# A change to a kernel

A Trainium2 kernel in raw Bass. Each change is traced through the code before it is run; then its result is given, and at the end why.

## The kernel

This version passes the check below. Parts that the changes do not touch are left out, as marked.

~~~python
import concourse.bass as bass
from concourse import mybir
from contextlib import ExitStack
def vit_tower_kernel(nc, xt, w_tok, tok_b, cls_tok, w1t, w2t, bb2, quant, w_in_t, g_in, w_out_t, g_out,
                     h_res, x_int, h_att, out):
    fp32, bf16, i16, i32 = mybir.dt.float32, mybir.dt.bfloat16, mybir.dt.int16, mybir.dt.int32
    ALU = mybir.AluOpType
    ACT = mybir.ActivationFunctionType
    AX = mybir.AxisListType
    B, N, D = out.shape
    HEADS, DH = 12, 64
    INNER = HEADS * DH
    KH = D // 2
    TOK = [(0, 128), (128, N - 128)]
    R1 = N - 128
    GRID = 14
    KC = 6
    HB = B // 2
    HID = g_out.shape[0]
    PACK = 6
    LN_EPS, RMS_EPS, Q_EPS = 1e-5, 1e-6, 1e-5
    SX1, ZX1, SW1, ZW1, SQ, ZQ, SK, ZK, SA, ZA, SV, ZV, SX2, ZX2, SW2, ZW2 = range(16)
    ctx = ExitStack()
    with ctx:
        def sb(name, shape, dt):
            return ctx.enter_context(nc.sbuf_tensor(name, shape, dt))
        def sem(name):
            return ctx.enter_context(nc.semaphore(name))
        def wait(eng, s, value):
            if isinstance(value, int) and value <= 0:
                return
            eng.wait_ge(s, value)
        def wait_apart(eng, s, value):
            wait(eng, s, value)
            if not isinstance(value, int):
                eng.sem_inc(s_apart[eng.engine], 1)
        psum = ctx.enter_context(nc.psum_tensor("psum", [128, 8, 512], fp32))
# ... lines 38 to 41 left out
        inv = sb("inv", [128, 16], fp32)
# ... lines 43 to 48 left out
        F_Q, F_K, F_V, F_EXP, F_O, F_Y = range(6)
        tokb = sb("tokb", [128, D], fp32)
# ... lines 51 to 53 left out
        clsb = sb("clsb", [B, D], fp32)
        wraw = sb("wraw", [128, KC, 5, D], fp32)
        weff = sb("weff", [128, 4, KC, D], fp32)
        wmix = sb("wmix", [128, 2, 2, D], fp32)
        xring = sb("xring", [128, PACK, KC * 128], fp32)
        hb = sb("hb", [128, PACK, D], fp32)
        hp = sb("hp", [128, PACK, D], fp32)
        st = sb("st", [128, PACK, 6], fp32)
        mv = sb("mv", [128, PACK, 2], fp32)
        ve = sb("ve", [128, PACK], fp32)
        rstd = sb("rstd", [128, PACK], fp32)
        rs = sb("rs", [128, PACK], fp32)
        xi = sb("xi", [128, PACK, D], i16)
        xb = sb("xb", [128, PACK, D], bf16)
        stage = wraw[:, :, :, :].rearrange("p a b c -> p (a b c)")
        stage_i = sb("stage_i", [128, 2 * 3 * INNER], i16)
        w1b = sb("w1b", [KH, 2, 3 * INNER], bf16)
# ... lines 71 to 100 left out
        s_weff0 = sem("weff_step")
        s_weffe = sem("weff_edge_step")
        s_stage_in = sem("stage_loaded")
        s_stage_free = sem("stage_used")
# ... lines 105 to 107 left out
        s_emb = sem("embedding_summed")
        s_h = sem("h_ready")
        s_st = sem("stats_ready")
        s_mv = sem("mean_var_ready")
        s_ve = sem("var_eps_ready")
        s_rstd = sem("rstd_ready")
        s_rs = sem("rstd_over_s_ready")
        s_xi = sem("x_int16_ready")
        s_xb = sem("x_quantised")
        s_hp = sem("h_plus_bias_ready")
        s_st1 = sem("stage1_stored")
        s_xq = [sem(f"xq_loaded_{p}") for p in range(2)]
        s_hin = [sem(f"h_loaded_{p}") for p in range(2)]
        full = {k: sem(f"{k}_summed") for k in ("xt", "qk", "v", "o", "y")}
# ... lines 122 to 146 left out
        INSIDE, TOP, BOTTOM, LEFT, RIGHT = 4, 1, 7, 3, 5
        CORNERS = [(0, 2), (6, 8)]
        P_IN = GRID - 2
        N_PACKS = P_IN + 5
        LAST = P_IN + 4
        STORES = 16 * (2 * PACK * (N_PACKS - 1) + 2 * 5)
        CONST_STEPS = 19
        MIXED = (1, 4)
        def weight_of(cls, chunk):
            quadrants = [(2 * chunk + half) // 3 for half in range(2)]
            hy, hxs = quadrants[0] // 2, [q % 2 for q in quadrants]
            row, col = cls // 3, cls % 3
            by_row = int((row == 0 and hy == 0) or (row == 2 and hy == 1))
            if col == 2 and chunk in MIXED:
                return wmix[:, MIXED.index(chunk), by_row, :]
            by_col = int((col == 0 and 0 in hxs) or (col == 2 and 1 in hxs))
            return weff[:, 2 * by_row + by_col, chunk, :]
# ... lines 164 to 184 left out
        FOLDS = len(list(folds()))
        def pack_rows(s, last):
            return B if last and s == 2 else 128
        SLOTS = [[("v", 3, 0), ("o", 1, -1), ("xt", 0, 1)],
# ... lines 189 to 193 left out
        PIECES = [p for slot in SLOTS for p in slot]
        PER = {"xt": 1, "qk": 6, "v": 4, "o": 3, "y": 2}
        NP = len(PIECES)
        def exists(b, d):
            return not isinstance(b, int) or 0 <= b + d < B
        def nth(kind, k, image):
            return PER[kind] * image + k + 1
        def bank_of(par, n):
            return 6 + (NP * par + n) % 2
        def before(b, n):
            back, m = 0, n - 2
            while back < 3:
                if m < 0:
                    back, m = back + 1, m + NP
                bb = b - back
                kind, k, d = PIECES[m]
                if exists(bb, d) and not (isinstance(bb, int) and bb < -1):
                    return kind, nth(kind, k, bb + d)
                m -= 2
            return None
        ORD = [0, 2, 1, 3]
        def images():
            return [(-1, 1), (0, 0)], [(B - 1, (B - 1) % 2), (B, B % 2)]
        U1 = 6
        NT = B * N // 128
        RT = B * N - NT * 128
        NPAIR = NT // 2 + 1
        LAGS = 7
# ... lines 222 to 229 left out
        zi3 = sb("zi3", [128, 2, D], i16)
        zb3 = sb("zb3", [128, 2, D], bf16)
        zT3 = sb("zT3", [KH, 2, 2, 2, 128], bf16)
        silu = sb("silu", [128, 2, HID], fp32)
        yy = sb("yy", [128, 2, HID], fp32)
        ysq = sb("ysq", [128, HID], bf16)
        yg = sb("yg", [128, 2, 2, HID], fp32)
        yi3 = sb("yi3", [128, 2, HID], i16)
        yb3 = sb("yb3", [128, 2, HID], bf16)
        yT3 = sb("yT3", [128, 2, 4, 128], bf16)
        oo = sb("oo", [128, 2, 2, D], fp32)
        pt = sb("pt", [128, 2, 2, 8, 2], fp32)
        MS, RMS, MAX, T_, A127, INV, S_, F_ = range(8)
        def val(which, par, k, rows, n=None):
            return pt[0:rows, which, par, k, 0:n]
        def pair_of(t):
            def pair(lag):
                if not isinstance(t, int):
                    return 128, 2
                return (128, 2) if 0 <= t - lag < NPAIR - 1 else (RT, 1) if t - lag == NPAIR - 1 else None
            return pair
        def over_pairs(eng, step):
            first = (LAGS + 3) // 2 * 2
            for t in range(first):
                step(t, t % 2)
            whole = (NPAIR - 1 - first) // 2 * 2
            with eng.Fori(0, whole // 2) as i:
                for j in range(2):
                    step(2 * i + first + j, j)
            for t in range(first + whole, NPAIR + LAGS):
                step(t, t % 2)
        def pair_rows(dram, j, rows, n):
            return dram[bass.ds(j * 256, rows * n), :].rearrange("(a p) d -> p a d", p=rows)
        def loads_of(j, par):
            return 16 * ((j - par) // 2 + 1) if isinstance(j, int) else 8 * (j - par) + 16
        def over_images(eng, step):
            for b in range(-1, 3):
                step(b, b % 2)
            with eng.Fori(0, (B - 6) // 2) as i:
                step(2 * i + 3, 1)
                step(2 * i + 4, 0)
            for b in range(B - 3, B + 1):
                step(b, b % 2)
        def dst_rows(dram, y, x, half, along_x):
            t0 = 1 + y * GRID + x
            img = dram[half * HB:(half + 1) * HB, :, :]
            if along_x:
                return img[:, bass.ds(t0, 4), :]
            return img[:, t0:t0 + 3 * GRID + 1:GRID, :]
        @block.sync
        def _(sp):
            sp.dma_start(wraw[:, :, :, :], w_tok).then_inc(s_wraw, 16)
            sp.dma_start(sc[:, :], quant.partition_broadcast(128)).then_inc(s_quant, 16)
            for dst, src in ((tokb, tok_b), (bb2b, bb2), (ginb, g_in), (goutb, g_out)):
                sp.dma_start(dst[:, :], src.partition_broadcast(128)).then_inc(s_bias, 16)
            sp.dma_start(clsb[:, :], cls_tok.partition_broadcast(B)).then_inc(s_bias, 16)
            def load_pack(i, last=False):
                for s in range(2 if last else PACK):
                    wait_apart(sp, s_emb, PACK * i + s - PACK + 1)
                    sp.dma_start(xring[:, s, :], xt[bass.ds(PACK * i + s, 1), :, :]
                                 .rearrange("a p n -> p (a n)")).then_inc(s_x[s], 16)
            load_pack(0)
            with sp.Fori(1, P_IN) as i:
                load_pack(i)
            weights = [w1t, w2t, w_in_t, w_out_t]
            for n, i in enumerate(range(P_IN, LAST)):
                load_pack(i)
                wait_apart(sp, s_stage_free, n)
                if n == 0:
                    sp.wait_ge(s_weffe, FOLDS)
                    sp.wait_ge(s_weff0, 4)
                w = weights[n]
                sp.dma_start(stage[0:w.shape[0], 0:w.shape[1]], w).then_inc(s_stage_in, 16)
            load_pack(LAST, last=True)
            sp.wait_ge(s_st1, STORES)
            def load_xq(image, par):
                for t, (t0, r) in enumerate(TOK):
                    sp.dma_start(xq[0:r, par, t, :], x_int[bass.ds(image, 1), t0:t0 + r, :]
                                 .rearrange("a n d -> (a n) d")).then_inc(s_xq[par], 16)
            def image_step(b, par):
                nxt = 1 - par
                if exists(b, 2):
                    wait_apart(sp, full["xt"], b + 1)
                    load_xq(b + 2, par)
                if exists(b, 1):
                    wait_apart(sp, s_h2, 2 * b)
                    for t, (t0, r) in enumerate(TOK):
                        sp.dma_start(hin[0:r, nxt, t, :], h_res[bass.ds(b + 1, 1), t0:t0 + r, :]
                                     .rearrange("a n d -> (a n) d")).then_inc(s_hin[nxt], 16)
                if exists(b, -1) and not (isinstance(b, int) and b < 0):
                    wait_apart(sp, s_h2, 2 * b)
                    for t, (t0, r) in enumerate(TOK):
                        sp.dma_start(h_att_img[bass.ds(b - 1, 1), t0:t0 + r, :]
                                     .rearrange("a n d -> (a n) d"), h2[0:r, nxt, t, :])\
                          .then_inc(s_h2st[nxt], 16)
            load_xq(0, 0)
            over_images(sp, image_step)
            for p in range(2):
                sp.wait_ge(s_h2st[p], 32 * (B // 2))
            def pair_step(t, par):
                if at := pair_of(t)(0):
                    r, n = at
                    wait_apart(sp, s_t["zc"], t - 1)
                    sp.dma_start(tin[0:r, par, 0:n, :], pair_rows(h_att, t, r, n)).then_inc(s_t3[par], 16)
            over_pairs(sp, pair_step)
            for p in range(2):
                sp.wait_ge(s_t3o[p], loads_of(NPAIR - 1 - (NPAIR - 1 - p) % 2, p))
        @block.scalar
        def _(act):
            def store(i, y, x, half, s, along_x):
                for src, dram in ((hp, h_res), (xb, x_int)):
                    act.dma_start(dst_rows(dram, y, x, half, along_x),
                                  src[:, s, :]).then_inc(s_st1, 16)
            def store_pack(i, y, x, along_x):
                act.wait_ge(s_xb, i + 1)
                act.wait_ge(s_hp, i + 1)
                for s in range(PACK):
                    g, half = s // 2, s % 2
                    if along_x:
                        store(i, y, x + 4 * g, half, s, True)
                    else:
                        store(i, y + 4 * g, x, half, s, False)
            with act.Fori(0, P_IN) as i:
                store_pack(i, i + 1, 1, True)
            store_pack(P_IN, 0, 1, True)
            store_pack(P_IN + 1, GRID - 1, 1, True)
            store_pack(P_IN + 2, 1, 0, False)
            store_pack(P_IN + 3, 1, GRID - 1, False)
            act.wait_ge(s_xb, N_PACKS + 2)
            act.wait_ge(s_hp, N_PACKS + 2)
            corners = [(0, 0), (0, GRID - 1), (GRID - 1, 0), (GRID - 1, GRID - 1)]
            for src, dram in ((hp, h_res), (xb, x_int)):
                for c, (y, x) in enumerate(corners):
                    p0 = (c % 2) * B
                    act.dma_start(dram[:, 1 + y * GRID + x, :], src[p0:p0 + B, c // 2, :]).then_inc(s_st1, 16)
                act.dma_start(dram[:, 0, :], src[0:B, 2, :]).then_inc(s_st1, 16)
            def read_piece(b, par, n):
                kind, k, d = PIECES[n]
                if not exists(b, d) or (isinstance(b, int) and b + d < 0):
                    return
                im, bank = b + d, bank_of(par, n)
                act.wait_ge(full[kind], nth(kind, k, im))
                if kind == "xt":
                    wait(act, full["v"], 4 * im)
                    src = psum[0:KH, bank, :].bitcast(bf16)[:, 0:2 * (N + 1)]\
                        .rearrange("p (c n) -> p c n", c=2)[:, :, 0:N]
                    act.activation(xT[:, :, :], src, ACT.Copy).then_inc(evac[kind], 1)
                elif kind == "qk":
                    if k in (0, 3):
                        wait(act, s_qkb, 2 * im - 1 + k // 3)
                    act.activation(qki[:, 2 * k:2 * k + 2, :], psum[:, bank, 0:2 * N]
                                   .rearrange("p (c n) -> p c n", c=2), ACT.Copy,
                                   scale=fac[:, F_Q:F_Q + 1] if k < 3 else fac[:, F_K:F_K + 1])\
                       .then_inc(evac[kind], 1)
                elif kind == "v":
                    t, half = k // 2, k % 2
                    r, W = TOK[t][1], INNER // 2
                    if k == 0:
                        wait(act, s_vb, im)
                    act.activation(vi[0:r, t, half * W:(half + 1) * W], psum[0:r, bank, 0:W], ACT.Copy,
                                   scale=fac[0:r, F_V:F_V + 1]).then_inc(evac[kind], 1)
                elif kind == "y":
                    r = TOK[k][1]
                    wait(act, s_h2, 2 * im - 1 + k)
                    act.activation(att[0:r, k, :], psum[0:r, bank, 0:D], ACT.Copy,
                                   scale=fac[0:r, F_Y:F_Y + 1]).then_inc(evac[kind], 1)
                else:
                    if k == 0:
                        wait(act, s_ob, im)
                    act.activation(oi[:, 2 * k:2 * k + 2, :], psum[:, bank, 0:2 * N]
                                   .rearrange("p (c n) -> p c n", c=2), ACT.Copy,
                                   scale=fac[:, F_O:F_O + 1]).then_inc(evac[kind], 1)
            act.wait_ge(s_step, CONST_STEPS)
            def image_step(b, par):
                n = 0
                for u in range(U1):
                    U = U1 * b + u
                    if exists(b, 0):
                        r = TOK[u % 2][1]
                        act.wait_ge(s_scores, U + 1)
                        wait(act, s_pi, U - 1)
                        act.activation(ex[0:r, u % 2, :, :].rearrange("p (a h) n -> p a h n", a=2),
                                       psum[0:r, 2 * (u % 2):2 * (u % 2) + 2, 0:2 * N]
                                       .rearrange("p a (h n) -> p a h n", h=2), ACT.Exp,
                                       scale=fac[0:r, F_EXP:F_EXP + 1]).then_inc(s_exp, 1)
                    if exists(b, 0) and u >= 2 or exists(b, -1) and u < 2 and not (isinstance(b, int) and b < 0):
                        G = (3 * b + u // 2 - 1)
                        gp = (par + u // 2 + 1) % 2
                        t0, r = TOK[u % 2]
                        w = 128 if u % 2 == 0 else R1 + 1
                        act.wait_ge(s_pt, U - 1)
                        wait(act, full["o"], G - 1)
                        src = psum[:, 4 + u % 2, :].bitcast(bf16)[:, 0:8 * w]\
                            .rearrange("p (h c q) -> p h c q", h=4, c=2)[:, :, :, 0:r]
                        act.activation(pT[:, gp, :, :, t0:t0 + r], src, ACT.Copy).then_inc(s_ptr, 1)
                    for _ in SLOTS[u]:
                        read_piece(b, par, n)
                        n += 1
# ... lines 428 to 495 left out
        def _(pool):
            nc.gpsimd.memset(ident[:, :], 0.0).then_inc(s_stepp, 1)
            nc.gpsimd.memset(ones[:, :], 1.0).then_inc(s_stepp, 1)
            nc.gpsimd.memset(neg_half[:, :], -0.5).then_inc(s_stepp, 1)
            nc.gpsimd.memset(pb[:, :, :, :], 0.0).then_inc(s_stepp, 1)
            nc.gpsimd.memset(vi[:, :, :], 0.0).then_inc(s_stepp, 1)
            pool.wait_ge(s_stepp, 5)
            nc.gpsimd.affine_select(out=ident[:, :], in_=ident[:, :], compare_op=ALU.not_equal, fill=1.0,
                                    base=0, pattern=[[-1, 128]], channel_multiplier=1).then_inc(s_stepp, 1)
            pool.wait_ge(s_wraw, 16)
            for count, (dst, one, two) in enumerate(folds()):
                if two is None:
                    pool.wait_ge(s_weff0, 4)
                    nc.gpsimd.tensor_copy(dst, one).then_inc(s_weffe, 1)
                else:
                    nc.gpsimd.tensor_tensor(dst, one, two, ALU.add).then_inc(s_weffe, 1)
                pool.wait_ge(s_weffe, count + 1)
            pool.wait_ge(s_bias, 80)
            pool.wait_ge(s_step, CONST_STEPS)
            def pack_factors(i, k, s0, s1, r):
                wait_apart(pool, s_mv, k + 1)
                nc.gpsimd.tensor_scalar(ve[0:r, s0:s1], mv[0:r, s0:s1, 1], LN_EPS, None, ALU.add)\
                    .then_inc(s_ve, 1)
                wait_apart(pool, s_ve, k + 1)
                nc.gpsimd.tensor_tensor(rstd[0:r, s0:s1], ve[0:r, s0:s1], neg_half[0:r, s0:s1], ALU.pow)\
                    .then_inc(s_rstd, 1)
                wait_apart(pool, s_rstd, k + 1)
                nc.gpsimd.tensor_scalar(rs[0:r, s0:s1], rstd[0:r, s0:s1], inv[0:r, SX1:SX1 + 1], None, ALU.mult)\
                    .then_inc(s_rs, 1)
                nc.gpsimd.tensor_tensor(hp[0:r, s0:s1, :], hb[0:r, s0:s1, :],
                                        bb2b[0:r, :].unsqueeze(1).to_broadcast([r, s1 - s0, D]), ALU.add)\
                    .then_inc(s_hp, 1)
            def store_done(i):
                wait_apart(pool, s_st1, 16 * 2 * PACK * i)
            pack_factors(0, 0, 0, PACK, 128)
            with pool.Fori(1, P_IN + 4) as i:
                store_done(i)
                pack_factors(i, i, 0, PACK, 128)
            store_done(LAST)
            for s in range(3):
                pack_factors(LAST, LAST + s, s, s + 1, pack_rows(s, True))
            def hin_count(image, par):
                return 32 * ((image - par) // 2 + 1) if isinstance(image, int) else 16 * (image - par) + 32
            def h2_count(image, par):
                return 32 * ((image - par) // 2) if isinstance(image, int) else 16 * (image - par)
            def image_step(b, par):
                if exists(b, -1):
                    nxt = 1 - par
                    wait_apart(pool, s_hin[nxt], hin_count(b - 1, nxt))
                    if not isinstance(b, int) or b > 2:
                        wait_apart(pool, s_h2st[nxt], h2_count(b - 1, nxt))
                    for t, (_, r) in enumerate(TOK):
                        pool.wait_ge(evac["y"], 2 * b - 1 + t)
                        nc.gpsimd.tensor_tensor(h2[0:r, nxt, t, :], hin[0:r, nxt, t, :], att[0:r, t, :], ALU.add)\
                            .then_inc(s_h2, 1)
            over_images(pool, image_step)
            def pair_step(t, par):
                pair, oth, g = pair_of(t), 1 - par, nc.gpsimd
                if at := pair(4):
                    r, n = at
                    wait_apart(pool, s_t["square"], t - 3)
                    wait_apart(pool, s_t["y_factors"], t - 5)
                    g.tensor_scalar(val(1, par, MS, r, n), val(1, par, T_, r, n), 1.0 / HID, RMS_EPS,
                                    ALU.mult, ALU.add).then_inc(s_t["yms"], 1)
# ... lines 560 to 581 left out
        def _(dve):
# ... lines 583 to 590 left out
            def const(ins):
                ins.then_inc(s_step, 1)
                n[0] += 1
                dve.wait_ge(s_step, n[0])
# ... lines 595 to 599 left out
            def col(t, k):
                return t[:, k:k + 1]
# ... lines 602 to 616 left out
            const(v.memset(pt[...], 0.0))
            def clip(dst, src, s, r, which):
                return v.tensor_scalar(dst, src, lo[0:r, which:which + 1], hi[0:r, which:which + 1],
                                       ALU.max, ALU.min)
            def slot_stats(k, s, r, cls_row=False):
                if cls_row:
                    v.tensor_copy(hb[0:r, s, :], clsb[0:r, :]).then_inc(s_h, 1)
                else:
                    dve.wait_ge(s_emb, k + 1)
                    v.tensor_tensor(hb[0:r, s, :], psum[0:r, s, 0:D], tokb[0:r, :], ALU.add).then_inc(s_h, 1)
                dve.wait_ge(s_h, k + 1)
                v.bn_stats(st[0:r, s, :], hb[0:r, s, :]).then_inc(s_st, 1)
            def quantise(k, s0, s1, r):
                dve.wait_ge(s_rs, k + 1)
                for s in range(s0, s1):
                    ins = v.tensor_scalar(xi[0:r, s, :], hb[0:r, s, :], mv[0:r, s, 0:1], rs[0:r, s:s + 1],
                                          ALU.subtract, ALU.mult)
                ins.then_inc(s_xi, 1)
                dve.wait_ge(s_xi, k + 1)
            def pack_step(i):
                if not isinstance(i, int) or i > 0:
                    dve.wait_ge(s_hp, i)
                for s in range(PACK):
                    slot_stats(PACK * i + s, s, 128)
                wait_apart(dve, s_st, PACK * (i + 1))
                for s in range(PACK):
                    ins = v.bn_aggr(mv[:, s, :], st[:, s, :])
                ins.then_inc(s_mv, 1)
                quantise(i, 0, PACK, 128)
                wait(dve, s_st1, 16 * 2 * PACK * i)
                clip(xb[:, :, :], xi[:, :, :], None, 128, ZX1).then_inc(s_xb, 1)
            pack_step(0)
            with dve.Fori(1, P_IN) as i:
                pack_step(i)
            def quantise_weight(n, rows, cols, dst, scale, low, high):
                v.tensor_scalar(stage_i[0:rows, 0:cols], stage[0:rows, 0:cols], scale, None, ALU.mult)\
                    .then_inc(s_stage_free, 1)
                dve.wait_ge(s_stage_free, n + 1)
                v.tensor_scalar(dst, stage_i[0:rows, 0:cols], low, high, ALU.max, ALU.min).then_inc(s_wq, 1)
            def ternary_weight(n, k, rows, cols, dst):
                v.tensor_reduce(wsum[0:rows, k:k + 1], stage[0:rows, 0:cols], AX.X, ALU.add,
                                apply_absolute_value=True).then_inc(s_wsum, 1)
                dve.wait_ge(s_wmean, k + 1)
                v.tensor_scalar(wdeq[:, k:k + 1], psum[:, 7, k:k + 1], 1.0 / (rows * cols), Q_EPS,
                                ALU.mult, ALU.max).then_inc(s_wsc, 1)
                dve.wait_ge(s_wsc, 2 * k + 1)
                v.reciprocal(wsc[:, k:k + 1], wdeq[:, k:k + 1]).then_inc(s_wsc, 1)
                dve.wait_ge(s_wsc, 2 * k + 2)
                quantise_weight(n, rows, cols, dst, wsc[0:rows, k:k + 1], -1.0, 1.0)
            for n_w, i in enumerate(range(P_IN, LAST)):
                pack_step(i)
                dve.wait_ge(s_stage_in, 16 * (n_w + 1))
                if n_w == 0:
                    quantise_weight(0, KH, 6 * INNER, w1b[:, :, :].rearrange("p c n -> p (c n)"),
                                    inv[0:KH, SW1:SW1 + 1], lo[0:KH, ZW1:ZW1 + 1], hi[0:KH, ZW1:ZW1 + 1])
                elif n_w == 1:
                    quantise_weight(1, 128, KC * D, w2b[:, :, :].rearrange("p c n -> p (c n)"),
                                    inv[:, SW2:SW2 + 1], lo[:, ZW2:ZW2 + 1], hi[:, ZW2:ZW2 + 1])
                elif n_w == 2:
                    ternary_weight(2, 0, KH, 4 * HID, winb[:, :, :].rearrange("p c n -> p (c n)"))
                else:
                    ternary_weight(3, 1, 128, 4 * D, woutb[:, :, :].rearrange("p c n -> p (c n)"))
            dve.wait_ge(s_hp, LAST)
            dve.wait_ge(s_st1, 16 * 2 * PACK * LAST)
            for s in range(3):
                k, r = PACK * LAST + s, pack_rows(s, True)
                slot_stats(k, s, r, cls_row=(s == 2))
                dve.wait_ge(s_st, k + 1)
                v.bn_aggr(mv[0:r, s, :], st[0:r, s, :]).then_inc(s_mv, 1)
                quantise(LAST + s, s, s + 1, r)
                clip(xb[0:r, s, :], xi[0:r, s, :], None, r, ZX1).then_inc(s_xb, 1)
            def image_step(b, par):
                nxt = 1 - par
                for u in range(U1):
                    U = U1 * b + u
                    p, r = u % 2, TOK[u % 2][1]
                    if exists(b, 0):
                        dve.wait_ge(s_exp, U + 1)
                        v.tensor_reduce(zsum[0:r, p, :], ex[0:r, p, :, :], AX.X, ALU.add).then_inc(s_zsum, 1)
                    if exists(b, 0 if u else -1):
                        rb = TOK[1 - p][1]
                        dve.wait_ge(s_pi, U)
                        wait(dve, s_pt, U - 3)
                        clip(pb[0:rb, (u - 1) % 3, :, 0:N], pi[0:rb, 1 - p, :, 0:N], None, rb, ZA)\
                            .then_inc(s_pb, 1)
                    if exists(b, 0):
                        dve.wait_ge(s_zsum, U + 1)
                        v.reciprocal(zinv[0:r, p, :], zsum[0:r, p, :]).then_inc(s_zinv, 1)
                    if u == 1 and exists(b, 0):
                        dve.wait_ge(evac["v"], 4 * (b + 1))
                        wait(dve, full["o"], 3 * (b - 1))
                        clip(vb[:, par, :, :], vi[:, :, :], None, 128, ZV).then_inc(s_vb, 1)
                    if u == 3 and exists(b, -1) and not (isinstance(b, int) and b < 0):
                        dve.wait_ge(evac["o"], 3 * b)
                        wait(dve, full["y"], 2 * b - 2)
                        clip(ob[:, :, 0:N], oi[:, :, :], None, 128, ZX2).then_inc(s_ob, 1)
                    if u in (3, 4) and exists(b, 1):
                        half = 0 if u == 3 else 1
                        dve.wait_ge(evac["qk"], 6 * (b + 1) + 3 * (half + 1))
                        wait(dve, s_scores, 6 * b)
                        clip(qkb[:, nxt, 6 * half:6 * half + 6, 0:N], qki[:, 6 * half:6 * half + 6, :], None,
                             128, (ZQ, ZK)[half]).then_inc(s_qkb, 1)
                    if exists(b, 0):
                        dve.wait_ge(s_zinv, U + 1)
                        v.scalar_tensor_tensor(pi[0:r, p, :, 0:N], ex[0:r, p, :, :], inv[0:r, SA:SA + 1],
                                               zinv[0:r, p, :].unsqueeze(2).to_broadcast([r, 4, N]),
                                               ALU.mult, ALU.mult).then_inc(s_pi, 1)
            over_images(dve, image_step)
            def factors(which, x, t, j, par, r, n):
                step, done = s_t[x + "_step"], s_t[x + "_factors"]
                V = lambda k: val(which, par, k, r, n)
# ... lines 728 to 808 left out
        def _(pe):
            mm = nc.tensor.matmul
            def tile(s, cls, p0, r):
                for c in range(KC):
                    last = mm(psum[p0:p0 + r, s, 0:D], xring[:, s, c * 128 + p0:c * 128 + p0 + r],
                              weight_of(cls, c), start=(c == 0), stop=(c == KC - 1))
                return last
            def pack(i, cls):
                for s in range(PACK):
                    pe.wait_ge(s_x[s], 16 * (i + 1))
                    wait(pe, s_h, PACK * (i - 1) + s + 1)
                    tile(s, cls, 0, 128).then_inc(s_emb, 1)
            pe.wait_ge(s_weff0, 4)
            pack(0, INSIDE)
            with pe.Fori(1, P_IN) as i:
                pack(i, INSIDE)
            for n, cls in enumerate([TOP, BOTTOM, LEFT, RIGHT]):
                pe.wait_ge(s_weffe, FOLDS)
                pack(P_IN + n, cls)
                if n >= 2:
                    k = n - 2
                    rows = KH if k == 0 else 128
                    pe.wait_ge(s_wsum, k + 1)
                    mm(psum[:, 7, k:k + 1], ones[0:rows, :], wsum[0:rows, k:k + 1], start=True, stop=True)\
                        .then_inc(s_wmean, 1)
            for s, pair in enumerate(CORNERS):
                pe.wait_ge(s_x[s], 16 * N_PACKS)
                pe.wait_ge(s_h, PACK * (LAST - 1) + s + 1)
                for side, cls in enumerate(pair):
                    last = tile(s, cls, side * B, B)
                last.then_inc(s_emb, 1)
            pe.wait_ge(s_h, PACK * LAST + 3)
            pe.wait_ge(s_wq, 4)
            def product(b, par, n):
# ... lines 843 to 865 left out
                elif kind == "v":
                    t, half = k // 2, k % 2
                    t0, r = TOK[t]
                    W = INNER // 2
# ... lines 870 to 873 left out
                elif kind == "o":
                    G = 3 * im + k
# ... lines 876 to 892 left out
            def xq_count(image, par):
                return 32 * ((image - par) // 2 + 1) if isinstance(image, int) else 16 * (image - par) + 32
            def image_step(b, par):
                n = 0
                for u in range(U1):
                    U = U1 * b + u
                    if exists(b, 0) and u >= 2 or exists(b, -1) and u < 2 and not (isinstance(b, int) and b < 0):
                        r = TOK[u % 2][1]
                        w = 128 if u % 2 == 0 else R1 + 1
                        pe.wait_ge(s_pb, U - 1)
                        wait(pe, s_ptr, U - 3)
                        dst = psum[:, 4 + u % 2, :].bitcast(bf16)[:, 0:8 * w]\
                            .rearrange("p (h c q) -> p h c q", h=4, c=2)
                        for j in range(4):
                            for c in range(2):
                                last = nc.tensor.transpose(dst[:, j, c, 0:r],
                                                           pb[0:r, (u - 2) % 3, j, c * 128:(c + 1) * 128],
                                                           ident[0:r, 0:r])
                        last.then_inc(s_pt, 1)
                    product(b, par, n)
                    n += 1
                    if exists(b, 1 if u == 5 else 0):
                        w, ip = (u + 1) % U1, par if u < 5 else 1 - par
                        t0, r = TOK[w % 2]
                        if u == 5:
                            pe.wait_ge(s_qkb, 2 * b + 4)
                        wait(pe, s_exp, U)
                        for i in range(4):
                            head, po = 4 * (w // 2) + i, (i % 2) * DH
                            c = head // 2
                            last = mm(psum[0:r, 2 * (w % 2) + i % 2, (i // 2) * N:(i // 2 + 1) * N],
                                      qkb[po:po + DH, ip, c, t0:t0 + r], qkb[po:po + DH, ip, 6 + c, 0:N],
                                      start=True, stop=True)
                        last.then_inc(s_scores, 1)
                    for _ in SLOTS[u][1:]:
                        product(b, par, n)
                        n += 1
# ... lines 930 to 974 left out
def kernel(**inputs):
# ... lines 976 to 979 left out
    B, IMG, _, C = x.shape
    P, G = 16, 14
    D = inputs["L0_tok_W"].shape[1]
    v = x.reshape(B, G, 2, P // 2, G, 2, P // 2, C).transpose(0, 1, 4, 2, 5, 3, 6, 7).reshape(B, G, G, 768)
    h = B // 2
    def along_x(y):
        return v[:, y, 1:13].reshape(2, h, 3, 4, 768).transpose(2, 0, 1, 3, 4).reshape(6, 128, 768)
    def along_y(c):
        return v[:, 1:13, c].reshape(2, h, 3, 4, 768).transpose(2, 0, 1, 3, 4).reshape(6, 128, 768)
# ... lines 989 to 993 left out
    def halves(a, p):
        n, k = a.shape
        return a.T.reshape(k // p, p, n).transpose(1, 0, 2).reshape(p, k // p * n)
# ... lines 997 to 1007 left out
    aps = [nc.dram_tensor(k, a.shape, mybir.dt.from_np(a.dtype), kind="ExternalInput").ap()
           for k, a in arrays.items()]
    N = G * G + 1
    h_res = nc.dram_tensor("h_res", (B, N, D), mybir.dt.float32, kind="Internal").ap()
    x_int = nc.dram_tensor("x_int", (B, N, D), mybir.dt.bfloat16, kind="Internal").ap()
    h_att = nc.dram_tensor("h_att", (B, N, D), mybir.dt.float32, kind="Internal").ap()
    out = nc.dram_tensor("out", (B, N, D), mybir.dt.float32, kind="ExternalOutput").ap()
# ... lines 1015 to 1018 left out
~~~

## The check

Each version is built for the chip and then run in the instruction-level simulator with its race detector on. The run must end, and the outputs must be finite and agree with the reference within bounds. A version can fail by a data race, a semaphore race, a deadlock, NaN or inf, wrong values, a read of memory that it has not written, or a refusal by the build. The simulator fills memory that was never written with NaN and refuses most reads of bytes that still belong to an earlier tile. The race detector takes semaphore waits and drains, with what follows from them, as order. Queue order serves between TensorE's matmuls and transposes, except in the row-tile case below; on another engine it does not order a compute instruction's write after an earlier compute instruction's read, whatever the distance. It also counts as data races, when nothing orders them, two engines on one PSUM bank and 32-partition quadrant, reads included; two matmuls from different row tiles of one tiling mode into one bank and quadrant; and two Pool instructions in which different Q7 cores both read or both write the same 16 partitions, the cores being counted from each operand's start partition. A wait on an engine's compute instruction covers its earlier compute instructions. Most reads of SBUF or PSUM bytes last written under another tensor's name are refused, padding included.

## Change 1, to the kernel above

~~~diff
--- before.py
+++ after.py
@@ -56,15 +56,15 @@
         weff = sb("weff", [128, 4, KC, D], fp32)
         wmix = sb("wmix", [128, 2, 2, D], fp32)
         xring = sb("xring", [128, PACK, KC * 128], fp32)
-        hb = sb("hb", [128, PACK, D], fp32)
-        hp = sb("hp", [128, PACK, D], fp32)
+        hb = sb("hb", [128, 2, PACK, D], fp32)
+        hp = sb("hp", [128, 2, PACK, D], fp32)
         st = sb("st", [128, PACK, 6], fp32)
-        mv = sb("mv", [128, PACK, 2], fp32)
+        mv = sb("mv", [128, 2, PACK, 2], fp32)
         ve = sb("ve", [128, PACK], fp32)
         rstd = sb("rstd", [128, PACK], fp32)
-        rs = sb("rs", [128, PACK], fp32)
+        rs = sb("rs", [128, 2, PACK], fp32)
         xi = sb("xi", [128, PACK, D], i16)
-        xb = sb("xb", [128, PACK, D], bf16)
+        xb = sb("xb", [128, 2, PACK, D], bf16)
         stage = wraw[:, :, :, :].rearrange("p a b c -> p (a b c)")
         stage_i = sb("stage_i", [128, 2 * 3 * INNER], i16)
         w1b = sb("w1b", [KH, 2, 3 * INNER], bf16)
@@ -115,7 +115,7 @@
         s_xi = sem("x_int16_ready")
         s_xb = sem("x_quantised")
         s_hp = sem("h_plus_bias_ready")
-        s_st1 = sem("stage1_stored")
+        s_st1 = [sem(f"stage1_stored_{p}") for p in range(2)]
         s_xq = [sem(f"xq_loaded_{p}") for p in range(2)]
         s_hin = [sem(f"h_loaded_{p}") for p in range(2)]
         full = {k: sem(f"{k}_summed") for k in ("xt", "qk", "v", "o", "y")}
@@ -149,8 +149,9 @@
         P_IN = GRID - 2
         N_PACKS = P_IN + 5
         LAST = P_IN + 4
-        STORES = 16 * (2 * PACK * (N_PACKS - 1) + 2 * 5)
+        STORED = [PACK * LAST * 16 + 16 * 10, PACK * LAST * 16]
         CONST_STEPS = 19
+        PEEL = P_IN - 2
         MIXED = (1, 4)
         def weight_of(cls, chunk):
             quadrants = [(2 * chunk + half) // 3 for half in range(2)]
@@ -230,10 +231,10 @@
         zi3 = sb("zi3", [128, 2, D], i16)
         zb3 = sb("zb3", [128, 2, D], bf16)
         zT3 = sb("zT3", [KH, 2, 2, 2, 128], bf16)
-        silu = sb("silu", [128, 2, HID], fp32)
-        yy = sb("yy", [128, 2, HID], fp32)
+        xflat = xring[:, :, :].rearrange("p a b -> p (a b)")
+        yg = xflat[:, 0:4 * HID].rearrange("p (a b c) -> p a b c", a=2, b=2)
+        silu, yy = [xflat[:, 2 * k * HID:2 * (k + 1) * HID].rearrange("p (a b) -> p a b", a=2) for k in (2, 3)]
         ysq = sb("ysq", [128, HID], bf16)
-        yg = sb("yg", [128, 2, 2, HID], fp32)
         yi3 = sb("yi3", [128, 2, HID], i16)
         yb3 = sb("yb3", [128, 2, HID], bf16)
         yT3 = sb("yT3", [128, 2, 4, 128], bf16)
@@ -291,17 +292,11 @@
             load_pack(0)
             with sp.Fori(1, P_IN) as i:
                 load_pack(i)
-            weights = [w1t, w2t, w_in_t, w_out_t]
-            for n, i in enumerate(range(P_IN, LAST)):
+            for i in range(P_IN, LAST):
                 load_pack(i)
-                wait_apart(sp, s_stage_free, n)
-                if n == 0:
-                    sp.wait_ge(s_weffe, FOLDS)
-                    sp.wait_ge(s_weff0, 4)
-                w = weights[n]
-                sp.dma_start(stage[0:w.shape[0], 0:w.shape[1]], w).then_inc(s_stage_in, 16)
             load_pack(LAST, last=True)
-            sp.wait_ge(s_st1, STORES)
+            for p in range(2):
+                sp.wait_ge(s_st1[p], STORED[p])
             def load_xq(image, par):
                 for t, (t0, r) in enumerate(TOK):
                     sp.dma_start(xq[0:r, par, t, :], x_int[bass.ds(image, 1), t0:t0 + r, :]
@@ -336,33 +331,42 @@
                 sp.wait_ge(s_t3o[p], loads_of(NPAIR - 1 - (NPAIR - 1 - p) % 2, p))
         @block.scalar
         def _(act):
-            def store(i, y, x, half, s, along_x):
+            def store(par, y, x, half, s, along_x):
                 for src, dram in ((hp, h_res), (xb, x_int)):
                     act.dma_start(dst_rows(dram, y, x, half, along_x),
-                                  src[:, s, :]).then_inc(s_st1, 16)
-            def store_pack(i, y, x, along_x):
+                                  src[:, par, s, :]).then_inc(s_st1[par], 16)
+            def store_pack(i, par, y, x, along_x):
                 act.wait_ge(s_xb, i + 1)
                 act.wait_ge(s_hp, i + 1)
                 for s in range(PACK):
                     g, half = s // 2, s % 2
                     if along_x:
-                        store(i, y, x + 4 * g, half, s, True)
+                        store(par, y, x + 4 * g, half, s, True)
                     else:
-                        store(i, y + 4 * g, x, half, s, False)
-            with act.Fori(0, P_IN) as i:
-                store_pack(i, i + 1, 1, True)
-            store_pack(P_IN, 0, 1, True)
-            store_pack(P_IN + 1, GRID - 1, 1, True)
-            store_pack(P_IN + 2, 1, 0, False)
-            store_pack(P_IN + 3, 1, GRID - 1, False)
-            act.wait_ge(s_xb, N_PACKS + 2)
-            act.wait_ge(s_hp, N_PACKS + 2)
+                        store(par, y + 4 * g, x, half, s, False)
+            def load_weight(n):
+                w = (w1t, w2t, w_in_t, w_out_t)[n]
+                wait(act, s_stage_free, n)
+                act.dma_start(stage[0:w.shape[0], 0:w.shape[1]], w).then_inc(s_stage_in, 16)
+            act.wait_ge(s_weffe, FOLDS)
+            act.wait_ge(s_weff0, 4)
+            load_weight(0)
+            with act.Fori(0, PEEL // 2) as i:
+                for par in range(2):
+                    store_pack(2 * i + par, par, 2 * i + par + 1, 1, True)
+            for i in range(PEEL, LAST):
+                if (i - PEEL) in (0, 1, 3):
+                    load_weight((0, 1, 3).index(i - PEEL) + 1)
+                border = [(0, 1, True), (GRID - 1, 1, True), (1, 0, False), (1, GRID - 1, False)]
+                store_pack(i, i % 2, *((i + 1, 1, True) if i < P_IN else border[i - P_IN]))
+            act.wait_ge(s_xb, LAST + 2)
+            act.wait_ge(s_hp, LAST + 2)
             corners = [(0, 0), (0, GRID - 1), (GRID - 1, 0), (GRID - 1, GRID - 1)]
-            for src, dram in ((hp, h_res), (xb, x_int)):
+            for src, dram in ((xb, x_int), (hp, h_res)):
                 for c, (y, x) in enumerate(corners):
                     p0 = (c % 2) * B
-                    act.dma_start(dram[:, 1 + y * GRID + x, :], src[p0:p0 + B, c // 2, :]).then_inc(s_st1, 16)
-                act.dma_start(dram[:, 0, :], src[0:B, 2, :]).then_inc(s_st1, 16)
+                    act.dma_start(dram[:, 1 + y * GRID + x, :], src[p0:p0 + B, 0, c // 2, :]).then_inc(s_st1[0], 16)
+                act.dma_start(dram[:, 0, :], src[0:B, 0, 2, :]).then_inc(s_st1[0], 16)
             def read_piece(b, par, n):
                 kind, k, d = PIECES[n]
                 if not exists(b, d) or (isinstance(b, int) and b + d < 0):
@@ -512,28 +516,28 @@
                 pool.wait_ge(s_weffe, count + 1)
             pool.wait_ge(s_bias, 80)
             pool.wait_ge(s_step, CONST_STEPS)
-            def pack_factors(i, k, s0, s1, r):
+            def pack_factors(i, par, k, s0, s1, r):
                 wait_apart(pool, s_mv, k + 1)
-                nc.gpsimd.tensor_scalar(ve[0:r, s0:s1], mv[0:r, s0:s1, 1], LN_EPS, None, ALU.add)\
+                nc.gpsimd.tensor_scalar(ve[0:r, s0:s1], mv[0:r, par, s0:s1, 1], LN_EPS, None, ALU.add)\
                     .then_inc(s_ve, 1)
                 wait_apart(pool, s_ve, k + 1)
                 nc.gpsimd.tensor_tensor(rstd[0:r, s0:s1], ve[0:r, s0:s1], neg_half[0:r, s0:s1], ALU.pow)\
                     .then_inc(s_rstd, 1)
                 wait_apart(pool, s_rstd, k + 1)
-                nc.gpsimd.tensor_scalar(rs[0:r, s0:s1], rstd[0:r, s0:s1], inv[0:r, SX1:SX1 + 1], None, ALU.mult)\
-                    .then_inc(s_rs, 1)
-                nc.gpsimd.tensor_tensor(hp[0:r, s0:s1, :], hb[0:r, s0:s1, :],
+                nc.gpsimd.tensor_scalar(rs[0:r, par, s0:s1], rstd[0:r, s0:s1], inv[0:r, SX1:SX1 + 1], None,
+                                        ALU.mult).then_inc(s_rs, 1)
+                if not isinstance(i, int) or i > 1:
+                    wait_apart(pool, s_st1[par], 16 * PACK * (i - par))
+                nc.gpsimd.tensor_tensor(hp[0:r, par, s0:s1, :], hb[0:r, par, s0:s1, :],
                                         bb2b[0:r, :].unsqueeze(1).to_broadcast([r, s1 - s0, D]), ALU.add)\
                     .then_inc(s_hp, 1)
-            def store_done(i):
-                wait_apart(pool, s_st1, 16 * 2 * PACK * i)
-            pack_factors(0, 0, 0, PACK, 128)
-            with pool.Fori(1, P_IN + 4) as i:
-                store_done(i)
-                pack_factors(i, i, 0, PACK, 128)
-            store_done(LAST)
-            for s in range(3):
-                pack_factors(LAST, LAST + s, s, s + 1, pack_rows(s, True))
+            for i in range(2):
+                pack_factors(i, i, i, 0, PACK, 128)
+            with pool.Fori(0, LAST // 2 - 1) as i:
+                for par in range(2):
+                    pack_factors(2 * i + 2 + par, par, 2 * i + 2 + par, 0, PACK, 128)
+            pack_factors(LAST, 0, LAST, 2, 3, B)
+            pack_factors(LAST, 0, LAST + 1, 0, 2, 128)
             def hin_count(image, par):
                 return 32 * ((image - par) // 2 + 1) if isinstance(image, int) else 16 * (image - par) + 32
             def h2_count(image, par):
@@ -618,44 +622,49 @@
             def clip(dst, src, s, r, which):
                 return v.tensor_scalar(dst, src, lo[0:r, which:which + 1], hi[0:r, which:which + 1],
                                        ALU.max, ALU.min)
-            def slot_stats(k, s, r, cls_row=False):
-                if cls_row:
-                    v.tensor_copy(hb[0:r, s, :], clsb[0:r, :]).then_inc(s_h, 1)
+            def slot_stats(k, s, par, r, tile=None):
+                if tile is None:
+                    v.tensor_copy(hb[0:r, par, s, :], clsb[0:r, :]).then_inc(s_h, 1)
                 else:
-                    dve.wait_ge(s_emb, k + 1)
-                    v.tensor_tensor(hb[0:r, s, :], psum[0:r, s, 0:D], tokb[0:r, :], ALU.add).then_inc(s_h, 1)
+                    dve.wait_ge(s_emb, tile + 1)
+                    v.tensor_tensor(hb[0:r, par, s, :], psum[0:r, s, 0:D], tokb[0:r, :], ALU.add).then_inc(s_h, 1)
                 dve.wait_ge(s_h, k + 1)
-                v.bn_stats(st[0:r, s, :], hb[0:r, s, :]).then_inc(s_st, 1)
-            def quantise(k, s0, s1, r):
+                v.bn_stats(st[0:r, s, :], hb[0:r, par, s, :]).then_inc(s_st, 1)
+            def quantise(i, par, k, s0, s1, r):
                 dve.wait_ge(s_rs, k + 1)
                 for s in range(s0, s1):
-                    ins = v.tensor_scalar(xi[0:r, s, :], hb[0:r, s, :], mv[0:r, s, 0:1], rs[0:r, s:s + 1],
-                                          ALU.subtract, ALU.mult)
+                    ins = v.tensor_scalar(xi[0:r, s, :], hb[0:r, par, s, :], mv[0:r, par, s, 0:1],
+                                          rs[0:r, par, s:s + 1], ALU.subtract, ALU.mult)
                 ins.then_inc(s_xi, 1)
                 dve.wait_ge(s_xi, k + 1)
-            def pack_step(i):
-                if not isinstance(i, int) or i > 0:
-                    dve.wait_ge(s_hp, i)
+                if not isinstance(i, int) or i > 1:
+                    wait(dve, s_st1[par], 16 * PACK * (i - par))
+                clip(xb[0:r, par, s0:s1, :], xi[0:r, s0:s1, :], None, r, ZX1).then_inc(s_xb, 1)
+            def pack_step(i, par):
+                if not isinstance(i, int) or i > 1:
+                    dve.wait_ge(s_hp, i - 1)
                 for s in range(PACK):
-                    slot_stats(PACK * i + s, s, 128)
+                    slot_stats(PACK * i + s, s, par, 128, PACK * i + s)
                 wait_apart(dve, s_st, PACK * (i + 1))
                 for s in range(PACK):
-                    ins = v.bn_aggr(mv[:, s, :], st[:, s, :])
+                    ins = v.bn_aggr(mv[:, par, s, :], st[:, s, :])
                 ins.then_inc(s_mv, 1)
-                quantise(i, 0, PACK, 128)
-                wait(dve, s_st1, 16 * 2 * PACK * i)
-                clip(xb[:, :, :], xi[:, :, :], None, 128, ZX1).then_inc(s_xb, 1)
-            pack_step(0)
-            with dve.Fori(1, P_IN) as i:
-                pack_step(i)
+                if not isinstance(i, int) or i > 0:
+                    quantise(i - 1, 1 - par, i - 1, 0, PACK, 128)
+            for i in range(2):
+                pack_step(i, i)
+            with dve.Fori(0, PEEL // 2 - 1) as i:
+                for par in range(2):
+                    pack_step(2 * i + 2 + par, par)
             def quantise_weight(n, rows, cols, dst, scale, low, high):
                 v.tensor_scalar(stage_i[0:rows, 0:cols], stage[0:rows, 0:cols], scale, None, ALU.mult)\
                     .then_inc(s_stage_free, 1)
                 dve.wait_ge(s_stage_free, n + 1)
                 v.tensor_scalar(dst, stage_i[0:rows, 0:cols], low, high, ALU.max, ALU.min).then_inc(s_wq, 1)
-            def ternary_weight(n, k, rows, cols, dst):
+            def ternary_sum(k, rows, cols):
                 v.tensor_reduce(wsum[0:rows, k:k + 1], stage[0:rows, 0:cols], AX.X, ALU.add,
                                 apply_absolute_value=True).then_inc(s_wsum, 1)
+            def ternary_weight(n, k, rows, cols, dst):
                 dve.wait_ge(s_wmean, k + 1)
                 v.tensor_scalar(wdeq[:, k:k + 1], psum[:, 7, k:k + 1], 1.0 / (rows * cols), Q_EPS,
                                 ALU.mult, ALU.max).then_inc(s_wsc, 1)
@@ -663,9 +672,10 @@
                 v.reciprocal(wsc[:, k:k + 1], wdeq[:, k:k + 1]).then_inc(s_wsc, 1)
                 dve.wait_ge(s_wsc, 2 * k + 2)
                 quantise_weight(n, rows, cols, dst, wsc[0:rows, k:k + 1], -1.0, 1.0)
-            for n_w, i in enumerate(range(P_IN, LAST)):
-                pack_step(i)
-                dve.wait_ge(s_stage_in, 16 * (n_w + 1))
+            for n_w, i in enumerate(range(PEEL, LAST)):
+                pack_step(i, i % 2)
+                if n_w in (0, 1, 2, 4):
+                    dve.wait_ge(s_stage_in, 16 * ((0, 1, 2, 4).index(n_w) + 1))
                 if n_w == 0:
                     quantise_weight(0, KH, 6 * INNER, w1b[:, :, :].rearrange("p c n -> p (c n)"),
                                     inv[0:KH, SW1:SW1 + 1], lo[0:KH, ZW1:ZW1 + 1], hi[0:KH, ZW1:ZW1 + 1])
@@ -673,18 +683,27 @@
                     quantise_weight(1, 128, KC * D, w2b[:, :, :].rearrange("p c n -> p (c n)"),
                                     inv[:, SW2:SW2 + 1], lo[:, ZW2:ZW2 + 1], hi[:, ZW2:ZW2 + 1])
                 elif n_w == 2:
+                    ternary_sum(0, KH, 4 * HID)
+                elif n_w == 3:
                     ternary_weight(2, 0, KH, 4 * HID, winb[:, :, :].rearrange("p c n -> p (c n)"))
+                elif n_w == 4:
+                    ternary_sum(1, 128, 4 * D)
                 else:
                     ternary_weight(3, 1, 128, 4 * D, woutb[:, :, :].rearrange("p c n -> p (c n)"))
-            dve.wait_ge(s_hp, LAST)
-            dve.wait_ge(s_st1, 16 * 2 * PACK * LAST)
-            for s in range(3):
-                k, r = PACK * LAST + s, pack_rows(s, True)
-                slot_stats(k, s, r, cls_row=(s == 2))
-                dve.wait_ge(s_st, k + 1)
-                v.bn_aggr(mv[0:r, s, :], st[0:r, s, :]).then_inc(s_mv, 1)
-                quantise(LAST + s, s, s + 1, r)
-                clip(xb[0:r, s, :], xi[0:r, s, :], None, r, ZX1).then_inc(s_xb, 1)
+            K = PACK * LAST
+            dve.wait_ge(s_hp, LAST - 1)
+            slot_stats(K, 2, 0, B)
+            dve.wait_ge(s_st, K + 1)
+            v.bn_aggr(mv[0:B, 0, 2, :], st[0:B, 2, :]).then_inc(s_mv, 1)
+            quantise(LAST - 1, 1, LAST - 1, 0, PACK, 128)
+            for s in range(2):
+                slot_stats(K + 1 + s, s, 0, 128, K + s)
+            dve.wait_ge(s_st, K + 3)
+            for s in range(2):
+                ins = v.bn_aggr(mv[:, 0, s, :], st[:, s, :])
+            ins.then_inc(s_mv, 1)
+            quantise(LAST, 0, LAST, 2, 3, B)
+            quantise(LAST, 0, LAST + 1, 0, 2, 128)
             def image_step(b, par):
                 nxt = 1 - par
                 for u in range(U1):
@@ -825,8 +844,8 @@
             for n, cls in enumerate([TOP, BOTTOM, LEFT, RIGHT]):
                 pe.wait_ge(s_weffe, FOLDS)
                 pack(P_IN + n, cls)
-                if n >= 2:
-                    k = n - 2
+                if n % 2 == 1:
+                    k = n // 2
                     rows = KH if k == 0 else 128
                     pe.wait_ge(s_wsum, k + 1)
                     mm(psum[:, 7, k:k + 1], ones[0:rows, :], wsum[0:rows, k:k + 1], start=True, stop=True)\
~~~

### Trace

1. Hunks in order.
 - `hb`, `hp`, `mv`, `rs`, `xb` gain a parity dimension; `xi`, `st`, `ve`, `rstd` stay single.
 - `s_st1` becomes two semaphores. `STORES` becomes `STORED`, and `PEEL = P_IN - 2`.
 - `yg`, `silu`, `yy` become views of `xring`.
 - sync: weight loads leave; the final wait is on both `s_st1`.
 - scalar: stores per parity, `load_weight` added, corner stores read parity 0.
 - gpsimd: `pack_factors` takes `par` and waits for stores only before `hp`; the class row goes first.
 - vector: `quantise(i - 1)` runs inside `pack_step(i)`; the weight schedule is stretched from four packs to six; the tail is reordered.
 - tensor: the `wsum` matmuls move to n = 1 and 3.

2. Numbers. P_IN = 12, LAST = 16, N_PACKS = 17, PEEL = 10. `dst_rows` gives HB*4 = 128 rows, so HB = 32 and B = 64. D is 192 (KH = 96), and `yT3` with four 128-chunks gives HID = 512.

3. Space. Growth per partition is 4608 + 4608 + 2304 + 48 + 24 = 11592 B. Removed are 4096 + 4096 + 8192 = 16384 B. The total shrinks.

4. Do the views fit `xring`? It has 6*768 = 4608 elements. `yg` takes 0..2047, `silu` 2048..3071, `yy` 3072..4095. They are disjoint, inside, and under one tensor name. Every load of `xring` is met by `pe.wait_ge(s_x[s], ...)`, and the last matmul reads come before stage 2 on the tensor queue. Writes in the later stage depend on later matmuls, and a wait on those covers the corner reads. The stage 3 writers are partly left out (factors, pair_step); their rotation over the buffers is untouched by the diff.

5. Store counts. One pack adds 12*16 = 192 to its parity. `16 * PACK * (i - par)` = 96*(i-par), which is 192 per earlier pack of that parity: i = 2 gives 192 (pack 0), i = 9 gives 768 (packs 1,3,5,7), i = 16 gives 1536 (eight packs). `STORED` = [1696, 1536]; the even side adds ten DMAs. Exact.

6. Can a different increment meet such a wait? Stores of pack i start only after `act.wait_ge(s_xb, i + 1)` and `act.wait_ge(s_hp, i + 1)`, and both waiters sit before the writes that raise those. The corner stores wait for 18 on each: 16 packs plus two. Closed by those two lines.

7. Vector loop, i = 0 and 1. Pack 0 fills parity 0, with no quantise. Pack 1 writes `st` again after `bn_aggr(0)` read it: `dve.wait_ge(s_h, k + 1)` after the following add covers the earlier aggregate before `bn_stats` writes. Then `quantise(0, 0, ...)`, `s_rs` >= 1. The first loop trip is pack 2, whose `quantise(1, 1)` has a register wait of 96*(1-1) = 0, which is met at once, rightly, since `xb` parity 1 is fresh.

8. Middle trip, pack 6. `dve.wait_ge(s_hp, 5)` means `hp(4)` is done, so the Pool reads of `hb[:,0]` and of `mv[:,0]` are over. The vector engine's own reads in quantise(4) ended at `s_xi` in pack 5. `rs[:,0]` is rewritten by Pool only after `s_mv` >= 7, whose increment follows quantise(4). `xi` single-buffered: quantise(5) overwrites what clip(4) read; the `s_h` waits of pack 6 cover clip(4). `quantise` ends its writes with a wait on `s_xi` before clip reads.

9. Pool. `ve` is rewritten after the `s_rstd` wait of the previous pack. `rstd` is rewritten after the wait on `s_ve`, which covers the earlier `rs` instruction. The Trainium skill warns that consecutive Pool instructions are no barrier between Q7 cores; all operands of `pack_factors` start at partition 0, and each dependency has a wait. `Fori(0, 7)` covers packs 2..15. `hp[:, par]` is rewritten after its store count. Adjacent register waits (`s_xi` then `s_st1`) stood in the same pairing before, now with another value; the operands are plain affine expressions.

10. Weight loads against `wraw`. `load_weight(0)` follows `s_weffe` >= FOLDS and `s_weff0` >= 4, the two waits the sync version had, now on scalar. The fold bodies are left out. The tensor engine reads only `weff` and `wmix`. Loads 1, 2, 3 wait for `s_stage_free` 1, 2, 3, attached to the instruction that reads `stage`; `ternary_sum` is earlier on that engine. `s_stage_in` cannot mix loads, as the vector engine has waited for 16n before freeing.

11. Deadlock through scalar? At i = 10, load 1 needs free 1, after vector pack 10, whose quantise(9) needs 768 (packs up to 7 stored). At i = 11, load 2 needs free 2, after vector pack 11, whose quantise(10) needs 960 on parity 0 (packs up to 8). Vector then waits 48 after pack 12, whose quantise(11) needs packs up to 9. At i = 13, load 3 needs free 3, after vector pack 13, whose quantise(12) needs packs up to 10; scalar has issued 12. Pack 13's `s_hp` >= 12 needs hp(11), which needs pack 9 stored. No cycle.

12. Tensor part. At n = 1, after pack 13, `s_wsum` >= 1 comes after vector pack 12; `ternary_weight(2, 0)` waits `s_wmean` >= 1 after pack 13. At n = 3, `s_wsum` >= 2 comes after vector pack 14. Bank 7 column 0 was read before `ternary_sum(1)` raised the count, so no two engines meet in bank 7. Vector pack 13 needs only `s_emb`, given before the PE wait. No cycle.

13. Tail. `s_hp` >= 15 frees parity 0. The class row makes `s_h` 97, `s_st` 97, `s_mv` 17; Pool k = 16 waits 17. quantise(15, parity 1) waits 1344, which is packs 1..13. Corners wait `s_emb` 97 and 98, raise `s_h` to 98 and 99, `s_st` to 99, `s_mv` to 18; Pool k = 17 waits 18. PE waits `s_h` >= 99. `s_xi` goes 17, 18. Slot 2 and slots 0:2 are disjoint in `hb`, `mv`, `rs`, `xi`, `xb` and `hp`. B = 64 rows are written and 64 stored from slot 2.

14. Destinations. Packs 0..9 give y = 1..10, i = 10, 11 give y = 11, 12, and borders follow in the TOP, BOTTOM, LEFT, RIGHT order of the matmuls. Corners read slots 0, 1 at partitions 0 and 64. All DRAM cells are covered once.

15. Weighing: no fault appears. The riskiest new access is the rewriting of `hb[:, par]` one pack ahead, closed by `dve.wait_ge(s_hp, i - 1)` with the `s_xi` wait of the preceding step. What remains is unseen code using the `xring` views. The forecast is a pass.

Verdict before the run: it passes the check (chance of passing: 87 in 100).

### Result

The version passed the check.

## Why change 1 passed

A near version failed with a semaphore race:

~~~text
SemaphoreRace: Activation (I-473) increments semaphore 130:stage1_stored from 192 to 208 and is not ordered after Pool (I-1921)'s wait for it >= 192, which can be met by Activation (I-413) (incremented it to 16), Activation (I-416) (incremented it to 32), Activation (I-421) (incremented it to 48), Activation (I-424) (incremented it to 64), Activation (I-431) (incremented it to 80), Activation (I-434) (incremented it to 96), Activation (I-439) (incremented it to 112), Activation (I-442) (incremented it to 128), Activation (I-449) (incremented it to 144), Activation (I-452) (incremented it to 160), Activation (I-457) (incremented it to 176), Activation (I-460) (incremented it to 192) and also  [cut]
~~~

From that version to this one (the hunks that bear on the fault; 3 others are left out):

~~~diff
--- before.py
+++ after.py
@@ -116,5 +116,5 @@
         s_xb = sem("x_quantised")
         s_hp = sem("h_plus_bias_ready")
-        s_st1 = sem("stage1_stored")
+        s_st1 = [sem(f"stage1_stored_{p}") for p in range(2)]
         s_xq = [sem(f"xq_loaded_{p}") for p in range(2)]
         s_hin = [sem(f"h_loaded_{p}") for p in range(2)]
@@ -334,5 +335,5 @@
                 for src, dram in ((hp, h_res), (xb, x_int)):
                     act.dma_start(dst_rows(dram, y, x, half, along_x),
-                                  src[:, par, s, :]).then_inc(s_st1, 16)
+                                  src[:, par, s, :]).then_inc(s_st1[par], 16)
             def store_pack(i, par, y, x, along_x):
                 act.wait_ge(s_xb, i + 1)
@@ -527,5 +528,5 @@
                                         ALU.mult).then_inc(s_rs, 1)
                 if not isinstance(i, int) or i > 1:
-                    wait_apart(pool, s_st1, 16 * 2 * PACK * (i - 1))
+                    wait_apart(pool, s_st1[par], 16 * PACK * (i - par))
                 nc.gpsimd.tensor_tensor(hp[0:r, par, s0:s1, :], hb[0:r, par, s0:s1, :],
                                         bb2b[0:r, :].unsqueeze(1).to_broadcast([r, s1 - s0, D]), ALU.add)\
@@ -638,5 +639,5 @@
                 dve.wait_ge(s_xi, k + 1)
                 if not isinstance(i, int) or i > 1:
-                    wait(dve, s_st1, 16 * 2 * PACK * (i - 1))
+                    wait(dve, s_st1[par], 16 * PACK * (i - par))
                 clip(xb[0:r, par, s0:s1, :], xi[0:r, s0:s1, :], None, r, ZX1).then_inc(s_xb, 1)
             def pack_step(i, par):
~~~

The place that could most easily break is the reuse of `hp` and `xb` while the other parity's stores are in flight. The rule comes from the message: an increment that a wait does not count and that is not ordered after it must not be able to help meet it.

The near version used one `s_st1` with `wait_apart(pool, s_st1, 16 * 2 * PACK * (i - 1))`. For pack 2 that is 192, pack 0's twelve stores at 16 each. Pack 1's stores need only `s_xb` and `s_hp` at 2, both reachable before Pool's wait. The reported step "from 192 to 208" is likely pack 1's first store. Its increments could fill the count while a pack 0 store still reads `hp`. The Trainium skill describes the same hazard for two DMAs in flight that share one semaphore.

Here `.then_inc(s_st1[par], 16)` and `wait_apart(pool, s_st1[par], 16 * PACK * (i - par))` keep 192 for pack 2, but only even packs count. The next even stores are pack 2's own, held by `act.wait_ge(s_hp, i + 1)` at 3, which Pool raises after its wait. The Vector wait before `clip` is protected likewise through `s_xb`.

On a chip. No chip run of this version is shown, and a pass in the simulator leaves that open.

The trace in hindsight. The forecast was right. Step 6 decided it: it asks whether another increment can meet the store wait, and closes it with the scalar waits on `s_xb` and `s_hp`. Step 5's counts recompute: 192 per pack, 768 for pack 9, 1536 for pack 16, totals 1696 and 1536.

Step 15 ranks `hb` as the riskiest access, while the near run shows the store semaphore to be the sharper edge.

Step 12 says "Vector pack 13 needs only `s_emb`"; it also waits for `s_hp` at 12 and, through `quantise(12)`, for `s_rs` at 13 and 1152 on parity 0. No cycle follows.

Step 2's "D is 192" is a guess from left-out shapes. Steps 4 and 10 lean on unseen stage 3 and fold lines. The pass settles both doubts for the simulator only.

To carry over. When a buffer filled for DMA stores is doubled, check whether the other half's stores can raise the semaphore that a reuse wait reads; if so, give each half its own semaphore and confirm that its next increment is held behind that wait.
